# A change to a kernel

A Trainium2 kernel in raw Bass for eight cores. Each change is traced through the code before it is run; then its result is given, and at the end why.

## The inputs

From the reference program:

~~~python
kernel_name = 'mk_seq_preln_d1_jaxref_2048_707b64'
~~~

The reference program's inputs, by name, type and shape, before any split over the cores:

~~~text
L0_attn_x: float32 [4, 2048, 2048]
L0_attn_Wq: float32 [2048, 2048]
L0_attn_Wk: float32 [2048, 2048]
L0_attn_Wv: float32 [2048, 2048]
L0_attn_Wo: float32 [2048, 2048]
L0_attn_rms_w: float32 [2048]
L0_ffn_W1: float32 [8192, 2048]
L0_ffn_W2: float32 [2048, 8192]
L0_ffn_W3: float32 [8192, 2048]
~~~

## The kernel

This version passes the check below. Parts that the changes do not touch are left out, as marked.

~~~python
import itertools
import math
from contextlib import ExitStack
import numpy as np
import concourse.bass as bass
import concourse.mybir as mybir
from concourse.bass_utils import run_bass_kernel_spmd
F32 = mybir.dt.float32
BF16 = mybir.dt.bfloat16
AF = mybir.ActivationFunctionType
ALU = mybir.AluOpType
D = 2048
NH = 16
T = 1024
NTC = 8
C = 128
EPS = 1e-5
W2SCALE = 1.0 / math.sqrt(8192.0)
def _slopes():
    start = 2.0 ** (-(2.0 ** (-(math.log2(NH) - 3))))
    s = np.array([start * start ** i for i in range(NH)], dtype=np.float64)
    return np.exp(-s)
def _popcount_parity(a):
    v = a.copy()
    out = np.zeros_like(v)
    while v.any():
        out ^= (v & 1)
        v >>= 1
    return out
def rotary_tables(t0):
    freq = (1.0 / 1024.0) ** np.linspace(0.0, 1.0, 32)
    theta = np.arange(t0, t0 + T, dtype=np.float64)[:, None] * freq[None, :]
    theta = theta.reshape(NTC, C, 32).transpose(1, 0, 2).reshape(C, NTC * 32)
    return np.cos(theta).astype(np.float32), np.sin(theta).astype(np.float32)
# ... lines 35 to 61 left out
def tile_lhsT(W):
    K, M = W.shape
    nk, nm = K // 128, M // 128
    t = W.reshape(nk, 128, nm, 128).transpose(2, 1, 0, 3)
    return np.ascontiguousarray(t.reshape(nm, 128, nk * 128))
def tile_rhs(W):
    return np.ascontiguousarray(W.reshape(16, 128, 4, 512).transpose(2, 1, 0, 3).reshape(4, 128, 16 * 512))
def bitrev5(x):
    r = 0
    for b in range(5):
        r |= ((x >> b) & 1) << (4 - b)
    return r
class Sems:
    def __init__(self, nc):
        self.nc = nc
        self.by_name = {}
    def __call__(self, name):
        if name not in self.by_name:
            self.by_name[name] = self.nc.alloc_semaphore(name)
        return self.by_name[name]
ORDER5 = [bitrev5(i) for i in range(32)]
MORDER = [2 * q for q in ORDER5] + [2 * q + 1 for q in ORDER5]
LEVELS = (16, 8, 4, 2, 1)
PAIRS_A_STEP = 4
W2_RING = 8
W2_EARLY = 4
S_FIRST = 20
# ... lines 89 to 112 left out
    by_step, at = [], 0
    for mi in range(64):
        upto = at
# ... lines 116 to 118 left out
        at = upto
    by_step.append(range(at, len(pairs)))
    return pairs, by_step, slot_of, ended_by
PAIRS, PAIRS_BY_STEP, SLOT_OF, ENDED_BY = butterfly_plan()
# ... lines 123 to 133 left out
    upto = {}
# ... lines 135 to 138 left out
OUT_TILES, TILES_UPTO = out_tiles()
def ahead(g, p, kind):
    if g == 0 and p < 3:
        return p + 3 * kind
    return 40 * g + 2 * p + kind
def own(g, m, kind):
    return 40 * g + 16 + 3 * m + kind
def outward(t, n):
    return 160 + 4 * t + n
def evacuation_counts():
    by_vector, by_scalar = [], []
    for g in range(4):
        for p in range(8):
            by_vector += [1, 1]
            by_scalar += [1, 0] if g or p > 2 else [1, 1] if p == 0 else [1, 0] if p == 1 else [0, 0]
        for m in range(8):
            by_vector += [1, 0, 1]
            by_scalar += [1, 1, 1]
    by_vector += [1] * 32
    by_scalar += [0] * 32
    return list(itertools.accumulate(by_vector)), list(itertools.accumulate(by_scalar))
VECTOR_READ, SCALAR_READ = evacuation_counts()
def turn_ahead(g, p):
    return 24 * g + p
def turn_own(g, m, q):
    return 24 * g + 8 + 2 * m + q
def build_program():
    nc = bass.Bass("TRN2", target_bir_lowering=False)
    s = Sems(nc)
    x_h = nc.dram_tensor("x", [T, D], F32, kind="ExternalInput")
    xa_h = nc.dram_tensor("xa", [T, D], F32, kind="ExternalInput")
    wq_h = nc.dram_tensor("wq_t", [4, 128, 8192], F32, kind="ExternalInput")
    wk_h = nc.dram_tensor("wk_t", [4, 128, 8192], F32, kind="ExternalInput")
    wv_h = nc.dram_tensor("wv_t", [4, 128, 8192], F32, kind="ExternalInput")
    wo_h = nc.dram_tensor("wo_t", [4, 128, 8192], F32, kind="ExternalInput")
    w1_h = nc.dram_tensor("w1_t", [64, 128, 2048], F32, kind="ExternalInput")
    w3_h = nc.dram_tensor("w3_t", [64, 128, 2048], F32, kind="ExternalInput")
    w2_h = nc.dram_tensor("w2_t", [4, 32, 128, 1024], F32, kind="ExternalInput")
    tables_h = nc.dram_tensor("tables", [128, 1024], F32, kind="ExternalInput")
    small_h = nc.dram_tensor("small", [128, 160], F32, kind="ExternalInput")
    rmsr_h = nc.dram_tensor("rms_rows", [4, 128, 512], F32, kind="ExternalInput")
    dm_h = nc.dram_tensor("dmask", [4, 128, 512], F32, kind="ExternalInput")
    qd_h = nc.dram_tensor("qdec", [4, 128, 512], F32, kind="ExternalInput")
    out_h = nc.dram_tensor("out", [T, D], F32, kind="ExternalOutput")
    xp_hbm = nc.dram_tensor("xp_s", [NTC, 128, D], F32, kind="Internal")
    def place(name, cols, dtype, at):
        with ExitStack() as st:
            if at:
                st.enter_context(nc.sbuf_tensor(f"under_{name}", [128, at // 2], BF16))
            return st.enter_context(nc.sbuf_tensor(name, [128, cols], dtype))
    def bank(name, cols, dtype, at):
        with ExitStack() as st:
            if at:
                st.enter_context(nc.psum_tensor(f"under_{name}", [128, at * 512], F32))
            return st.enter_context(nc.psum_tensor(name, [128, cols], dtype))
    xln = place("xln", 16 * T, BF16, 0)
    OT = place("OT", 16 * T, BF16, 32768)
    xlna = place("xlna", 16 * T, BF16, 65536)
    slotC, slotD, slotA, slotB = [place(f"slot{n}", 8192, BF16, 98304 + 16384 * i) for i, n in enumerate("CDAB")]
    slotE = place("slotE", 8192, BF16, 167936)
    WK, WV, WQ = (slotA, slotD, slotB, slotE), (slotB, slotE, slotC, slotA), (slotC, slotA, slotD, slotB)
    WO = [xlna[:, 0:8192], xlna[:, 8192:16384], slotC[:, :], slotD[:, :]]
    xland = [place(f"xland{i}", D, F32, 40960 + 8192 * i) for i in range(2)]
    xn = [place(f"xn{i}", D, BF16, 57344 + 4096 * i) for i in range(2)]
    tables = place("tables_s", 1024, F32, 163840)
    cosm, sinm, cosp, sinp = [tables[:, 256 * i:256 * (i + 1)] for i in range(4)]
    ktok = [place(f"ktok{i}", 512, BF16, 184320 + 1024 * i) for i in range(2)]
    vtok = [place(f"vtok{i}", 512, BF16, 186368 + 1024 * i) for i in range(2)]
    vdec = [place(f"vdec{i}", 512, BF16, 188416 + 1024 * i) for i in range(2)]
    qtok = place("qtok", 512, BF16, 190464)
# ... lines 209 to 231 left out
    orstd = place("orstd", NTC, F32, 211968)
    xs = [place(f"xs{i}", D, F32, at) for i, at in enumerate((167936, 131072, 139264, 147456))]
# ... lines 234 to 243 left out
    pP = [bank(f"pP{i}", 512, F32, i) for i in range(3)]
    pA = bank("pA", 512, F32, 3)
    pS = bank("pS", 512, F32, 6)
    pO = bank("pO", 512, F32, 7)
    pX = [bank(f"pX{i}", 1024, BF16, 4 + i) for i in range(2)]
    pg = [bank("pg0", T, F32, 6), bank("pg1", T, F32, 2)]
    pl = [bank("pl0", T, F32, 0), bank("pl1", T, F32, 4)]
    p8 = [bank(f"p8_{i}", 512, F32, i) for i in range(8)]
    def w2_tile(mblk, d, p):
        if mblk == 0 and d == 1 and p >= W2_RING:
            return xln[:, (p - W2_RING) * 512:(p - W2_RING + 1) * 512]
        return w2ring[p % W2_RING][:, d * 512:(d + 1) * 512]
    HALF = [slice(0, 512), slice(512, 1024)]
    HEAD = [slice(h * 128, (h + 1) * 128) for h in range(4)]
    def quarter(n):
        return slice(n * 512, (n + 1) * 512)
    def col(k, half):
        return slice(k * T + half * 512, k * T + (half + 1) * 512)
    def row(k):
        return slice(k * T, (k + 1) * T)
    def of_chunk(k, tc):
        return slice(k * T + tc * 128, k * T + (tc + 1) * 128)
    def o_cell(h, tc):
        at = ((h // 4 * NTC + tc) * 4 + h % 4) * 128
        return slice(at, at + 128)
    def rotated_part(t):
        return t[:, :].rearrange("p (x d) -> p x d", d=64)[:, :, 0:32]
    def passed_part(t):
        return t[:, :].rearrange("p (x d) -> p x d", d=64)[:, :, 32:64]
    def sync_program(e):
        def load_x(n):
            if n >= 2:
                e.wait_ge(s("ln1_normed"), n - 1)
            src = xa_h if n < 8 else x_h
            e.dma_start(out=xland[n % 2][:, :], in_=src.ap()[n % 8 * 128:(n % 8 + 1) * 128, :]
                        ).then_inc(s(f"x_landed{n % 2}"), 16)
        def load_tables(g):
            if g:
                e.wait_ge(s("masked"), 8 * g)
                e.wait_ge(s("q_decayed"), 8 * g)
                e.wait_ge(s("o_copied"), 8 * g)
            e.dma_start(out=dms[:, :], in_=dm_h.ap()[g]).then_inc(s("masks_landed"), 16)
            e.dma_start(out=qds[:, :], in_=qd_h.ap()[g]).then_inc(s("masks_landed"), 16)
            e.dma_start(out=rmss[:, :], in_=rmsr_h.ap()[g]).then_inc(s("masks_landed"), 16)
        def turn_qk(i):
            g, m = i // 8, i % 8
            if i:
                e.wait_ge(s("scored"), i)
                e.wait_ge(s("q_decayed"), i)
            e.wait_ge(s("rotated"), turn_own(g, m, 0) + 1)
            e.wait_ge(s("proj_act"), SCALAR_READ[own(g, m, 0)])
            e.dma_start_transpose(out=qkT[:, 512:1024].rearrange("p (h t) -> p h t", h=4), in_=ktok[m % 2][:, :]
                                  ).then_inc(s("qk_placed"), 16)
            e.wait_ge(s("rotated"), turn_own(g, m, 1) + 1)
            e.wait_ge(s("proj_act"), SCALAR_READ[own(g, m, 2)])
            e.dma_start_transpose(out=qkT[:, 0:512].rearrange("p (h t) -> p h t", h=4), in_=qtok[:, :]
                                  ).then_inc(s("qk_placed"), 16)
        def turn_o(i):
            e.wait_ge(s("o_copied"), i + 1)
            at = i * 512
            e.dma_start_transpose(out=OT[:, at:at + 512].rearrange("p (h t) -> p h t", h=4), in_=otok[:, :]
                                  ).then_inc(s("o_placed"), 16)
        for n in range(10):
            load_x(n)
            if n == 7:
                load_tables(0)
        for g in range(4):
            if g:
                turn_qk(8 * g - 1)
                turn_o(8 * g - 2)
                turn_o(8 * g - 1)
                load_tables(g)
            for m in range(8):
                if m >= 1:
                    turn_qk(8 * g + m - 1)
                if m >= 2:
                    turn_o(8 * g + m - 2)
        turn_qk(31)
        turn_o(30)
        turn_o(31)
        for gi in range(128):
            if gi == 0:
                e.wait_ge(s("gate_mm"), 1)
            elif gi >= 4:
                e.wait_ge(s("w2_combined"), gi - 3)
            e.dma_start(out=w2land[gi % 4][:, :], in_=w2_h.ap()[gi // 32, gi % 32]).then_inc(s(f"w2_landed{gi % 4}"), 16)
        for i in range(8):
            e.wait_ge(s(f"out_stored{i}"), 16 * 4)
    def gpsimd_program(e):
        def load_piece(src, block, c, dst, name):
            cut = slice(c * 2048, (c + 1) * 2048)
            e.dma_start(out=dst[:, cut], in_=src.ap()[block][:, cut]).then_inc(s(name), 16)
        def load_next(g, x):
            if g == 0 and 1 <= x <= 4:
                load_piece(wq_h, 0, x - 1, WQ[0], "wq_landed")
            if g and x < 4:
                if x == 0:
                    e.wait_ge(s("proj_mm"), own(g - 1, 7, 0) + 1)
                load_piece(wq_h, g, x, WQ[g], "wq_landed")
            first = 5 if g == 0 else 4
            if x == first and g:
                e.wait_ge(s("proj_mm"), own(g - 1, 7, 2) + 1)
            if g < 3 and first <= x < first + 4:
                load_piece(wk_h, g + 1, x - first, WK[g + 1], "wk_landed")
            if g < 3 and first + 4 <= x < first + 8:
                load_piece(wv_h, g + 1, x - first - 4, WV[g + 1], "wv_landed")
            if g == 3 and 4 <= x < 8:
                load_piece(wo_h, 2, x - 4, WO[2], "wo_landed2")
            if g == 3 and 8 <= x < 12:
                load_piece(wo_h, 3, x - 8, WO[3], "wo_landed3")
            if g == 3 and x == 8:
                e.wait_ge(s("proj_mm"), ahead(3, 7, 1) + 1)
            if g == 3 and 8 <= x < 12:
                load_piece(wo_h, 0, x - 8, WO[0], "wo_landed0")
            if g == 3 and 12 <= x < 16:
                load_piece(wo_h, 1, x - 12, WO[1], "wo_landed1")
        def rotate(n, j, dst):
            e.wait_ge(s("proj_vec"), VECTOR_READ[j])
            c, r = rotc[n % 2], rots[n % 2]
            c = c[:, :].rearrange("p (h s d) -> p h s d", h=4, s=2)
            r = r[:, :].rearrange("p (h s d) -> p h s d", h=4, s=2)
            o = dst[:, :].rearrange("p (h s d) -> p h s d", h=4, s=2)
            e.tensor_add(o[:, :, 0, 0:32], c[:, :, 0, :], r[:, :, 1, :])
            e.tensor_sub(o[:, :, 1, 0:32], c[:, :, 1, :], r[:, :, 0, :]).then_inc(s("rotated"), 1)
        def carry(g, u):
            e.wait_ge(s("state_updated"), 15 * g + u + 1)
            if u >= 7:
                i = 8 * g + u - 7
                if i:
                    e.wait_ge(s("o_mm"), i)
                e.tensor_copy(state_bf[:, :], state[:, :]).then_inc(s("state_cast"), 1)
            if u < 14:
                e.tensor_mul(state[:, :].rearrange("p (h d) -> p h d", h=4), state[:, :].rearrange("p (h d) -> p h d", h=4),
                             r128s[:, 4 * g:4 * g + 4].unsqueeze(2).broadcast_to([128, 4, 128])
                             ).then_inc(s("state_decayed"), 1)
        e.wait_ge(s("small_landed"), 16)
        e.wait_ge(s("tables_landed"), 16)
        for c in range(4):
            load_piece(wk_h, 0, c, WK[0], "wk_landed")
        for c in range(4):
            load_piece(wv_h, 0, c, WV[0], "wv_landed")
        for g in range(4):
            for p in range(8):
                x = 16 * g + p
                if p == 0 and g:
                    carry(g - 1, 14)
                load_next(g, p)
                if p >= 2:
# ... lines 392 to 417 left out
        for mi in range(64):
            if mi == 0:
                e.wait_ge(s("proj_mm"), outward(3, 3) + 1)
            elif mi == 1:
                e.wait_ge(s("xp_stored0"), 16 * 2)
                e.wait_ge(s("ln2_normed"), 5)
            else:
                e.wait_ge(s("gate_mm"), mi - 1)
            e.dma_start(out=wb1[mi % 2][:, :], in_=w1_h.ap()[MORDER[mi]]).then_inc(s(f"w1_landed{mi % 2}"), 16)
            if mi >= 2:
                e.wait_ge(s("lin_mm"), mi - 1)
            e.dma_start(out=wb3[mi % 2][:, :], in_=w3_h.ap()[MORDER[mi]]).then_inc(s(f"w3_landed{mi % 2}"), 16)
    def tensor_program(e):
        def project(j, lhs, rhs):
            if j >= 3:
                e.wait_ge(s("proj_vec"), VECTOR_READ[j - 3])
                e.wait_ge(s("proj_act"), SCALAR_READ[j - 3])
            for k in range(16):
                mm = e.matmul(pP[j % 3][:, :], lhs(k), rhs[:, quarter(k)], start=(k == 0), stop=(k == 15))
            mm.then_inc(s("proj_mm"), 1)
        def turn_normed(tag, n, src):
            e.wait_ge(s(f"{tag}_normed"), n + 1)
            for half in range(2):
                if n:
                    e.wait_ge(s(f"{tag}_placed"), 2 * n - 1 + half)
                for k in range(8):
                    t = e.transpose(pX[half][:, k * 128:(k + 1) * 128], src[:, (8 * half + k) * 128:(8 * half + k + 1) * 128],
                                    idents[:, :])
                t.then_inc(s(f"{tag}_turned"), 1)
        def score(i):
            e.wait_ge(s("qk_placed"), 32 * (i + 1))
            if i:
                e.wait_ge(s("masked"), i)
            for h in range(4):
                mm = e.matmul(pS[:, HEAD[h]], qkT[:, (4 + h) * 128:(5 + h) * 128], qkT[:, HEAD[h]], start=True, stop=True)
            mm.then_inc(s("scored"), 1)
        def attend(i):
            g, m = i // 8, i % 8
            e.wait_ge(s("masked"), i + 1)
            e.wait_ge(s("q_decayed"), i + 1)
            e.wait_ge(s("state_cast"), i + 1)
            if i:
                e.wait_ge(s("o_copied"), i)
            for h in range(4):
                e.matmul(pO[:, HEAD[h]], stil[:, HEAD[h]], vtok[m % 2][:, HEAD[h]], start=True, stop=False)
                mm = e.matmul(pO[:, HEAD[h]], qdT[:, HEAD[h]], state_bf[:, HEAD[h]], start=False, stop=True)
            mm.then_inc(s("o_mm"), 1)
        def add_to_state(g, u):
            if u < 8:
                e.wait_ge(s("rotated"), turn_ahead(g, u) + 1)
                e.wait_ge(s("proj_act"), SCALAR_READ[ahead(g, u, 0)])
                e.wait_ge(s("proj_vec"), VECTOR_READ[ahead(g, u, 1)])
            else:
                e.wait_ge(s("v_decayed"), 7 * g + u - 7)
                e.wait_ge(s("rotated"), turn_own(g, u - 8, 0) + 1)
                e.wait_ge(s("proj_act"), SCALAR_READ[own(g, u - 8, 0)])
            if 15 * g + u:
                e.wait_ge(s("state_updated"), 15 * g + u)
            for h in range(4):
                mm = e.matmul(pA[:, HEAD[h]], ktok[u % 2][:, HEAD[h]], vdec[u % 2][:, HEAD[h]], start=True, stop=True)
            mm.then_inc(s("state_mm"), 1)
        e.wait_ge(s("small_landed"), 16)
        turn_normed("ln1", 0, xn[0])
        turn_normed("ln1", 1, xn[1])
        e.wait_ge(s("wk_landed"), 64)
        for p in range(3):
            e.wait_ge(s("ln1_placed"), 2 * (p + 1))
            project(ahead(0, p, 0), lambda k: xlna[:, of_chunk(k, p)], WK[0])
            if p == 0:
                turn_normed("ln1", 2, xn[0])
        e.wait_ge(s("wv_landed"), 64)
        for p in range(3):
            project(ahead(0, p, 1), lambda k: xlna[:, of_chunk(k, p)], WV[0])
            if p == 0:
                turn_normed("ln1", 3, xn[1])
            else:
                add_to_state(0, p - 1)
        for g in range(4):
            for p in range(0 if g else 3, 8):
                if g == 0:
                    e.wait_ge(s("ln1_placed"), 2 * (p + 1))
                if p == 0:
                    e.wait_ge(s("wk_landed"), 64 * (g + 1))
                project(ahead(g, p, 0), lambda k: xlna[:, of_chunk(k, p)], WK[g])
                if g and p == 1:
                    attend(8 * g - 1)
                if p:
                    add_to_state(g, p - 1)
                if g == 0:
                    turn_normed("ln1", p + 1, xn[(p + 1) % 2])
                if p == 0:
                    e.wait_ge(s("wv_landed"), 64 * (g + 1))
                project(ahead(g, p, 1), lambda k: xlna[:, of_chunk(k, p)], WV[g])
                if g and p == 0:
                    score(8 * g - 1)
            for m in range(8):
                i = 8 * g + m
                if g == 0:
                    e.wait_ge(s("ln1_placed"), 2 * (8 + m + 1))
                project(own(g, m, 0), lambda k: xln[:, of_chunk(k, m)], WK[g])
                if m == 0:
                    add_to_state(g, 7)
                project(own(g, m, 1), lambda k: xln[:, of_chunk(k, m)], WV[g])
                if m >= 1:
                    score(i - 1)
                if g == 0 and m < 7:
                    turn_normed("ln1", 9 + m, xn[(9 + m) % 2])
                if m == 0:
                    e.wait_ge(s("wq_landed"), 64 * (g + 1))
                project(own(g, m, 2), lambda k: xln[:, of_chunk(k, m)], WQ[g])
                if m >= 1:
                    attend(i - 1)
                    add_to_state(g, 8 + m - 1)
        for t in range(8):
            for n in range(4):
                if t == 0:
                    e.wait_ge(s(f"wo_landed{n}"), 64)
                if n == 0:
                    e.wait_ge(s("o_placed"), 16 * (24 + t + 1))
                project(outward(t, n), lambda h: OT[:, o_cell(h, t)], WO[n])
                if t == 0 and n == 1:
                    score(31)
                if t == 0 and n == 2:
                    attend(31)
                if t and n == 2:
                    turn_normed("ln2", t - 1, xn2[(t - 1) % 2])
        def gate(mi, half):
            for k in range(16):
                mm = e.matmul(pg[mi % 2][:, HALF[half]], wb1[mi % 2][:, k * 128:(k + 1) * 128],
                              xln[:, col(k, half)], start=(k == 0), stop=(k == 15))
            return mm
        def lin(mi, half):
            for k in range(16):
                mm = e.matmul(pl[mi % 2][:, HALF[half]], wb3[mi % 2][:, k * 128:(k + 1) * 128],
                              xln[:, col(k, half)], start=(k == 0), stop=(k == 15))
            return mm
# ... lines 554 to 556 left out
        e.wait_ge(s("w3_landed0"), 16)
        e.wait_ge(s("proj_vec"), VECTOR_READ[outward(7, 2)])
        lin(0, 0)
        turn_normed("ln2", 7, xn2[1])
# ... lines 561 to 563 left out
        def hadamard(mi):
            e.wait_ge(s("gated"), mi + 1)
            e.matmul(pg[mi % 2][:, HALF[0]], H128s[:, :], htmp[mi % 2][:, HALF[0]], start=True, stop=True)
            e.matmul(pg[mi % 2][:, HALF[1]], H128s[:, :], htmp[mi % 2][:, HALF[1]], start=True,
                     stop=True).then_inc(s("had_mm"), 1)
        for mi in range(1, 64):
# ... lines 570 to 573 left out
            else:
                e.wait_ge(s("proj_vec"), VECTOR_READ[outward(7, 3)])
            for k in range(16):
                for half in range(2):
                    mm = e.matmul(pg[par][:, HALF[half]], wb1[par][:, k * 128:(k + 1) * 128],
                                  xln[:, col(k, half)], start=(k == 0), stop=(k == 15))
            mm.then_inc(s("gate_mm"), 1)
            hadamard(mi - 1)
            e.wait_ge(s(f"w3_landed{par}"), 16 * (mi // 2 + 1))
            if mi >= 2:
                e.wait_ge(s("gated"), mi - 1)
            for k in range(16):
                for half in range(2):
                    mm = e.matmul(pl[par][:, HALF[half]], wb3[par][:, k * 128:(k + 1) * 128],
                                  xln[:, col(k, half)], start=(k == 0), stop=(k == 15))
            mm.then_inc(s("lin_mm"), 1)
        def out_mm(mblk, at, tc):
            d, p = OUT_TILES[mblk][at]
            hs = SLOT_OF[2 * p + d] * T + tc * 128
            return e.matmul(p8[tc][:, :], hid[:, hs:hs + 128], w2_tile(mblk, d, p), start=(at == 0), stop=(at == 63))
        def tile_ready(mblk, at):
            d, p = OUT_TILES[mblk][at]
            e.wait_ge(s("w2_combined"), 32 * mblk + p + 1)
            if mblk == 0:
                e.wait_ge(s("butterflies"), ENDED_BY[2 * p + d])
        for mblk in range(4):
            for at in range(4):
                tile_ready(mblk, at)
            for tc in ((6, 7, 0, 1, 4, 5, 2, 3) if mblk == 0 else range(8)):
# ... lines 603 to 612 left out
                for at in range(4):
                    mm = out_mm(mblk, at, tc)
                    if tc == (3 if mblk == 0 else 7):
                        mm.then_inc(s("out_tiles"), 1)
            for at in range(4, 60):
                tile_ready(mblk, at)
                for tc in range(8):
                    mm = out_mm(mblk, at, tc)
                mm.then_inc(s("out_tiles"), 1)
            for at in range(60, 64):
                tile_ready(mblk, at)
            for tc in range(8):
                for at in range(60, 64):
                    mm = out_mm(mblk, at, tc)
                    if tc == 7:
                        mm.then_inc(s("out_tiles"), 1)
                    elif at == 63:
                        mm.then_inc(s("out_banks"), 1)
    def scalar_program(e):
        def root(tag, n):
            e.wait_ge(s(f"{tag}_aggr"), n + 1)
            if n >= 2:
                e.wait_ge(s(f"{tag}_normed"), n - 1)
            e.activation(out=lg[n % 2][:, :], in_=mv[n % 2][:, 1:2], func=AF.Ln, bias=eps_sb[:, :]).then_inc(s(f"{tag}_log"), 1)
            e.wait_ge(s(f"{tag}_log"), n + 1)
            e.activation(out=rstd[n % 2][:, :], in_=lg[n % 2][:, :], func=AF.Exp, scale=-0.5).then_inc(s(f"{tag}_rstd"), 1)
        def place_normed(tag, n, dst, tc):
            for half in range(2):
                e.wait_ge(s(f"{tag}_turned"), 2 * n + half + 1)
                e.activation(out=dst[:, :].rearrange("p (k t) -> p k t", t=T)[:, 8 * half:8 * half + 8, tc * 128:(tc + 1) * 128],
                             in_=pX[half][:, :].rearrange("p (k t) -> p k t", t=128), func=AF.Copy
                             ).then_inc(s(f"{tag}_placed"), 1)
        def pass_part(j, dst):
            e.wait_ge(s("proj_vec"), VECTOR_READ[j])
            e.activation(out=passed_part(dst), in_=passed_part(pP[j % 3]), func=AF.Copy).then_inc(s("proj_act"), 1)
        def copy_v(j, i):
            e.wait_ge(s("proj_mm"), j + 1)
            if i >= 2:
                e.wait_ge(s("o_mm"), i - 1)
            e.activation(out=vtok[i % 2][:, :], in_=pP[j % 3][:, :], func=AF.Copy).then_inc(s("proj_act"), 1)
        def load_x_again(t):
            if t == 0:
                e.wait_ge(s("proj_mm"), own(3, 7, 0) + 1)
            elif t < 4:
                e.wait_ge(s("proj_mm"), own(3, 7, 2) + 1)
            else:
                e.wait_ge(s(f"xp_stored{t % 4}"), 16 * (t // 4))
                e.wait_ge(s("ln2_normed"), t - 3)
            e.dma_start(out=xs[t % 4][:, :], in_=x_h.ap()[t * 128:(t + 1) * 128, :]).then_inc(s(f"x_again{t % 4}"), 16)
        def load_x(n):
            e.wait_ge(s("ln1_normed"), n - 1)
            e.dma_start(out=xland[n % 2][:, :], in_=x_h.ap()[(n - 8) * 128:(n - 7) * 128, :]
                        ).then_inc(s(f"x_landed{n % 2}"), 16)
        def rms_root(t):
            e.wait_ge(s("rms_mean"), t + 1)
            e.activation(out=olg[:, t:t + 1], in_=oms[:, t:t + 1], func=AF.Ln, bias=eps_sb[:, :]).then_inc(s("rms_log"), 1)
            e.wait_ge(s("rms_log"), t + 1)
            e.activation(out=orstd[:, t:t + 1], in_=olg[:, t:t + 1], func=AF.Exp, scale=-0.5).then_inc(s("rms_rstd"), 1)
        e.dma_start(out=small[:, :], in_=small_h.ap()).then_inc(s("small_landed"), 16)
        e.dma_start(out=tables[:, :], in_=tables_h.ap()).then_inc(s("tables_landed"), 16)
        e.wait_ge(s("eps_set"), 1)
        root("ln1", 0)
        root("ln1", 1)
        place_normed("ln1", 0, xlna, 0)
        place_normed("ln1", 1, xlna, 1)
        root("ln1", 2)
        pass_part(ahead(0, 0, 0), ktok[0])
        place_normed("ln1", 2, xlna, 2)
        pass_part(ahead(0, 1, 0), ktok[1])
        root("ln1", 3)
        place_normed("ln1", 3, xlna, 3)
        e.wait_ge(s("state_mm"), 1)
        pass_part(ahead(0, 2, 0), ktok[0])
        root("ln1", 4)
        for g in range(4):
            for p in range(0 if g else 3, 8):
                if p >= 2:
                    e.wait_ge(s("state_mm"), 15 * g + p - 1)
# ... lines 691 to 722 left out
        for t in range(8):
            if t < 7:
                load_x_again(t + 1)
            e.wait_ge(s("proj_vec"), VECTOR_READ[outward(t, 3)])
            e.dma_start(out=xp_hbm.ap()[t], in_=xs[t % 4][:, :]).then_inc(s(f"xp_stored{t % 4}"), 16)
            root("ln2", t)
            place_normed("ln2", t, xln, t)
        def keep_hidden(mi):
            e.wait_ge(s("had_mm"), mi + 1)
            e.activation(out=hid[:, row(MORDER[mi])], in_=pg[mi % 2][:, :], func=AF.Copy,
                         scale=W2SCALE).then_inc(s("hid_evac"), 1)
        for mi in range(64):
            par = mi % 2
            e.wait_ge(s("gate_mm"), mi + 1)
            if mi >= 2:
                e.wait_ge(s("gated"), mi - 1)
            e.activation(out=gsil[par][:, :], in_=pg[par][:, :], func=AF.Silu).then_inc(s("silu"), 1)
            if mi == 1:
                for i in range(4):
# ... lines 742 to 748 left out
        for mblk in range(4):
            for tc in range(8):
                if mblk:
                    e.wait_ge(s(f"out_stored{tc}"), 16 * mblk)
                e.dma_start(out=xpb[tc], in_=xp_hbm.ap()[tc][:, quarter(mblk)]).then_inc(s(f"xp_loaded{tc}"), 16)
            for tc in range(8):
                e.wait_ge(s("out_added"), mblk * 8 + tc + 1)
                e.dma_start(out=out_h.ap()[tc * 128:(tc + 1) * 128, quarter(mblk)], in_=xpb[tc]).then_inc(s(f"out_stored{tc}"), 16)
    def vector_program(e):
        def measure(tag, n, src, part):
            return e.bn_stats(mom[n % 2][:, 6 * part:6 * part + 6], src[:, quarter(part)])
        def gather_moments(tag, n):
            e.wait_ge(s(f"{tag}_measured"), n + 1)
            e.bn_aggr(mv[n % 2][:, :], mom[n % 2][:, :]).then_inc(s(f"{tag}_aggr"), 1)
        def norm(tag, n, dst, src):
            e.wait_ge(s(f"{tag}_rstd"), n + 1)
            if n >= 2:
                e.wait_ge(s(f"{tag}_turned"), 2 * n - 2)
            e.tensor_scalar(dst[:, :], src[:, :], mv[n % 2][:, 0:1], rstd[n % 2][:, :], ALU.subtract, ALU.mult
                            ).then_inc(s(f"{tag}_normed"), 1)
        def measure_x(n):
            e.wait_ge(s(f"x_landed{n % 2}"), 16 * (n // 2 + 1))
            for part in range(3):
                measure("ln1", n, xland[n % 2], part)
            measure("ln1", n, xland[n % 2], 3).then_inc(s("ln1_measured"), 1)
            gather_moments("ln1", n)
        def norm_x(n):
            norm("ln1", n, xn[n % 2], xland[n % 2])
        def rotary_products(n, j, cos, sin, tc):
            e.wait_ge(s("proj_mm"), j + 1)
            if n >= 2:
                e.wait_ge(s("rotated"), n - 1)
            src = rotated_part(pP[j % 3])
            for dst, tab in ((rotc[n % 2], cos), (rots[n % 2], sin)):
                mul = e.tensor_mul(dst[:, :].rearrange("p (x d) -> p x d", d=32), src,
                                   tab[:, tc * 32:(tc + 1) * 32].unsqueeze(1).broadcast_to([128, 8, 32]))
            mul.then_inc(s("proj_vec"), 1)
        def decay_v(g, x, src):
            return e.tensor_mul(vdec[x % 2][:, :].rearrange("p (h d) -> p h d", h=4), src[:, :].rearrange("p (h d) -> p h d", h=4),
                                kds[:, 4 * g:4 * g + 4].unsqueeze(2).broadcast_to([128, 4, 128]))
        def decay_v_ahead(g, p):
            j = ahead(g, p, 1)
            e.wait_ge(s("proj_mm"), j + 1)
            if p >= 2:
                e.wait_ge(s("state_mm"), 15 * g + p - 1)
            elif g:
                e.wait_ge(s("state_mm"), 15 * g)
            decay_v(g, p, pP[j % 3]).then_inc(s("proj_vec"), 1)
        def decay_v_own(g, m):
            e.wait_ge(s("proj_act"), SCALAR_READ[own(g, m, 1)])
            e.wait_ge(s("state_mm"), 15 * g + 8 + m - 1)
            decay_v(g, m, vtok[m % 2]).then_inc(s("v_decayed"), 1)
        def update_state(g, u):
            e.wait_ge(s("state_mm"), 15 * g + u + 1)
            if u == 0:
                if g:
                    e.wait_ge(s("state_cast"), 8 * g)
                e.tensor_copy(state[:, :], pA[:, :]).then_inc(s("state_updated"), 1)
            else:
                e.wait_ge(s("state_decayed"), 14 * g + u)
                e.tensor_add(state[:, :], state[:, :], pA[:, :]).then_inc(s("state_updated"), 1)
        def decay_q(i):
            e.wait_ge(s("qk_placed"), 32 * (i + 1))
            if i:
                e.wait_ge(s("o_mm"), i)
            if i % 8 == 0:
                e.wait_ge(s("masks_landed"), 48 * (i // 8 + 1))
            e.tensor_mul(qdT[:, :], qkT[:, 0:512], qds[:, :]).then_inc(s("q_decayed"), 1)
        def mask(i):
            e.wait_ge(s("scored"), i + 1)
            if i:
                e.wait_ge(s("o_mm"), i)
            e.tensor_mul(stil[:, :], pS[:, :], dms[:, :]).then_inc(s("masked"), 1)
        def keep_o(i):
            g, m = i // 8, i % 8
            e.wait_ge(s("o_mm"), i + 1)
            if i:
                e.wait_ge(s("o_placed"), 16 * i)
            e.bn_stats(omom[:, 24 * m + 6 * g:24 * m + 6 * g + 6], pO[:, :])
            e.tensor_mul(otok[:, :], pO[:, :], rmss[:, :]).then_inc(s("o_copied"), 1)
        def mean_square_o(t):
            e.wait_ge(s("o_copied"), 24 + t + 1)
            e.bn_aggr(omv[:, 2 * t:2 * t + 2], omom[:, 24 * t:24 * t + 24]).then_inc(s("rms_aggr"), 1)
            e.wait_ge(s("rms_aggr"), t + 1)
            e.scalar_tensor_tensor(oms[:, t:t + 1], omv[:, 2 * t:2 * t + 1], omv[:, 2 * t:2 * t + 1], omv[:, 2 * t + 1:2 * t + 2],
                                   ALU.mult, ALU.add).then_inc(s("rms_mean"), 1)
        e.memset(eps_sb[:, :], EPS).then_inc(s("eps_set"), 1)
        for n in range(3):
            measure_x(n)
            norm_x(n)
        e.wait_ge(s("small_landed"), 16)
        e.wait_ge(s("tables_landed"), 16)
        rotary_products(turn_ahead(0, 0), ahead(0, 0, 0), cosp, sinp, 0)
        rotary_products(turn_ahead(0, 1), ahead(0, 1, 0), cosp, sinp, 1)
# ... lines 843 to 889 left out
        def measure_sum(t, n):
            e.wait_ge(s("proj_vec"), VECTOR_READ[outward(t, n)])
            m = measure("ln2", t, xs[t % 4], n)
            if n == 3:
                m.then_inc(s("ln2_measured"), 1)
        for t in range(8):
            for n in range(4):
                j = outward(t, n)
                if n == 0:
                    e.wait_ge(s("rms_rstd"), t + 1)
                    e.wait_ge(s(f"x_again{t % 4}"), 16 * (t // 4 + 1))
                e.wait_ge(s("proj_mm"), j + 1)
                e.scalar_tensor_tensor(xs[t % 4][:, quarter(n)], pP[j % 3][:, :], orstd[:, t:t + 1], xs[t % 4][:, quarter(n)],
                                       ALU.mult, ALU.add).then_inc(s("proj_vec"), 1)
                if t == 0 and n == 0:
                    decay_q(31)
                if t == 0 and n == 1:
                    mask(31)
                if t == 0 and n == 2:
                    keep_o(31)
                    mean_square_o(7)
                if t and n == 0:
                    norm("ln2", t - 1, xn2[(t - 1) % 2], xs[(t - 1) % 4])
                if n:
                    measure_sum(t, n - 1)
# ... lines 915 to 917 left out
        def butterfly(n):
            a, b, to_a, to_b, step = PAIRS[n]
            e.wait_ge(s("hid_evac"), step + 1)
            if n:
                e.wait_ge(s("butterflies"), n)
            e.tensor_add(hid[:, row(to_a)], hid[:, row(a)], hid[:, row(b)])
            e.tensor_sub(hid[:, row(to_b)], hid[:, row(a)], hid[:, row(b)]).then_inc(s("butterflies"), 1)
        def combine(gi):
            mblk, p = gi // 32, gi % 32
            e.wait_ge(s(f"w2_landed{gi % 4}"), 16 * (gi // 4 + 1))
            if mblk == 0 and p < W2_EARLY:
                e.wait_ge(s("gate_mm" if p < 2 else "lin_mm"), 63)
            elif mblk == 0 and p < W2_RING:
                e.wait_ge(s("lin_mm"), 64)
# ... lines 932 to 1000 left out
    for core in range(8):
# ... lines 1002 to 1009 left out
def kernel(**inputs):
    in_maps = host_prep(inputs)
    nc = build_program()
    res = run_bass_kernel_spmd(nc, in_maps, core_ids=list(range(8)))
    out = np.empty((4, 2048, D), dtype=np.float32)
    for core in range(8):
        b, half = core // 2, core % 2
        out[b, half * T:(half + 1) * T, :] = res.results[core]["out"]
    return out
~~~

## The check

Each version is built for the chip and then run in the instruction-level simulator with its race detector on. The run must end, and the outputs must be finite and agree with the reference within bounds. A version can fail by a data race, a semaphore race, a deadlock, NaN or inf, wrong values, a read of memory that it has not written, or a refusal by the build. The simulator fills memory that was never written with NaN and refuses most reads of bytes that still belong to an earlier tile.

## Change 1, to the kernel above

~~~diff
--- before.py
+++ after.py
@@ -162,6 +162,10 @@
     return 24 * g + p
 def turn_own(g, m, q):
     return 24 * g + 8 + 2 * m + q
+def row_buffer(n):
+    return n % 3 if n < 9 else (n - 9) % 2
+def row_landed(n):
+    return sum(row_buffer(q) == row_buffer(n) for q in range(n + 1))
 def build_program():
     nc = bass.Bass("TRN2", target_bir_lowering=False)
     s = Sems(nc)
@@ -198,7 +202,7 @@
     slotE = place("slotE", 8192, BF16, 167936)
     WK, WV, WQ = (slotA, slotD, slotB, slotE), (slotB, slotE, slotC, slotA), (slotC, slotA, slotD, slotB)
     WO = [xlna[:, 0:8192], xlna[:, 8192:16384], slotC[:, :], slotD[:, :]]
-    xland = [place(f"xland{i}", D, F32, 40960 + 8192 * i) for i in range(2)]
+    xland = [place(f"xland{i}", D, F32, at) for i, at in enumerate((40960, 49152, 32768))]
     xn = [place(f"xn{i}", D, BF16, 57344 + 4096 * i) for i in range(2)]
     tables = place("tables_s", 1024, F32, 163840)
     cosm, sinm, cosp, sinp = [tables[:, 256 * i:256 * (i + 1)] for i in range(4)]
@@ -253,6 +257,12 @@
         if mblk == 0 and d == 1 and p >= W2_RING:
             return xln[:, (p - W2_RING) * 512:(p - W2_RING + 1) * 512]
         return w2ring[p % W2_RING][:, d * 512:(d + 1) * 512]
+    def proj_bank(j):
+        if j < 3:
+            return pP[j]
+        if j < 5:
+            return (pS, pO)[j - 3]
+        return pP[(j + 1) % 3]
     HALF = [slice(0, 512), slice(512, 1024)]
     HEAD = [slice(h * 128, (h + 1) * 128) for h in range(4)]
     def quarter(n):
@@ -272,11 +282,15 @@
         return t[:, :].rearrange("p (x d) -> p x d", d=64)[:, :, 32:64]
     def sync_program(e):
         def load_x(n):
-            if n >= 2:
-                e.wait_ge(s("ln1_normed"), n - 1)
+            if n >= 3:
+                e.wait_ge(s("ln1_normed"), n - 2)
+            if n == 3:
+                e.wait_ge(s("wk_landed3"), 16)
+            if n == 4:
+                e.wait_ge(s("wv_landed2"), 16)
             src = xa_h if n < 8 else x_h
-            e.dma_start(out=xland[n % 2][:, :], in_=src.ap()[n % 8 * 128:(n % 8 + 1) * 128, :]
-                        ).then_inc(s(f"x_landed{n % 2}"), 16)
+            e.dma_start(out=xland[row_buffer(n)][:, :], in_=src.ap()[n % 8 * 128:(n % 8 + 1) * 128, :]
+                        ).then_inc(s(f"x_landed{row_buffer(n)}"), 16)
         def load_tables(g):
             if g:
                 e.wait_ge(s("masked"), 8 * g)
@@ -332,7 +346,7 @@
     def gpsimd_program(e):
         def load_piece(src, block, c, dst, name):
             cut = slice(c * 2048, (c + 1) * 2048)
-            e.dma_start(out=dst[:, cut], in_=src.ap()[block][:, cut]).then_inc(s(name), 16)
+            e.dma_start(out=dst[:, cut], in_=src.ap()[block][:, cut]).then_inc(s(f"{name}{c}"), 16)
         def load_next(g, x):
             if g == 0 and 1 <= x <= 4:
                 load_piece(wq_h, 0, x - 1, WQ[0], "wq_landed")
@@ -348,15 +362,15 @@
             if g < 3 and first + 4 <= x < first + 8:
                 load_piece(wv_h, g + 1, x - first - 4, WV[g + 1], "wv_landed")
             if g == 3 and 4 <= x < 8:
-                load_piece(wo_h, 2, x - 4, WO[2], "wo_landed2")
+                load_piece(wo_h, 2, x - 4, WO[2], "wo2_landed")
             if g == 3 and 8 <= x < 12:
-                load_piece(wo_h, 3, x - 8, WO[3], "wo_landed3")
+                load_piece(wo_h, 3, x - 8, WO[3], "wo3_landed")
             if g == 3 and x == 8:
                 e.wait_ge(s("proj_mm"), ahead(3, 7, 1) + 1)
             if g == 3 and 8 <= x < 12:
-                load_piece(wo_h, 0, x - 8, WO[0], "wo_landed0")
+                load_piece(wo_h, 0, x - 8, WO[0], "wo0_landed")
             if g == 3 and 12 <= x < 16:
-                load_piece(wo_h, 1, x - 12, WO[1], "wo_landed1")
+                load_piece(wo_h, 1, x - 12, WO[1], "wo1_landed")
         def rotate(n, j, dst):
             e.wait_ge(s("proj_vec"), VECTOR_READ[j])
             c, r = rotc[n % 2], rots[n % 2]
@@ -376,12 +390,11 @@
                 e.tensor_mul(state[:, :].rearrange("p (h d) -> p h d", h=4), state[:, :].rearrange("p (h d) -> p h d", h=4),
                              r128s[:, 4 * g:4 * g + 4].unsqueeze(2).broadcast_to([128, 4, 128])
                              ).then_inc(s("state_decayed"), 1)
-        e.wait_ge(s("small_landed"), 16)
-        e.wait_ge(s("tables_landed"), 16)
         for c in range(4):
             load_piece(wk_h, 0, c, WK[0], "wk_landed")
         for c in range(4):
             load_piece(wv_h, 0, c, WV[0], "wv_landed")
+        e.wait_ge(s("small_landed"), 16)
         for g in range(4):
             for p in range(8):
                 x = 16 * g + p
@@ -428,13 +441,19 @@
                 e.wait_ge(s("lin_mm"), mi - 1)
             e.dma_start(out=wb3[mi % 2][:, :], in_=w3_h.ap()[MORDER[mi]]).then_inc(s(f"w3_landed{mi % 2}"), 16)
     def tensor_program(e):
-        def project(j, lhs, rhs):
-            if j >= 3:
-                e.wait_ge(s("proj_vec"), VECTOR_READ[j - 3])
-                e.wait_ge(s("proj_act"), SCALAR_READ[j - 3])
-            for k in range(16):
-                mm = e.matmul(pP[j % 3][:, :], lhs(k), rhs[:, quarter(k)], start=(k == 0), stop=(k == 15))
-            mm.then_inc(s("proj_mm"), 1)
+        def project_piece(j, c, lhs, rhs):
+            for k in range(4 * c, 4 * c + 4):
+                mm = e.matmul(proj_bank(j)[:, :], lhs(k), rhs[:, quarter(k)], start=(k == 0), stop=(k == 15))
+            if c == 3:
+                mm.then_inc(s("proj_mm"), 1)
+        def project(j, lhs, rhs, landed=None, upto=0):
+            if j >= 5:
+                e.wait_ge(s("proj_vec"), VECTOR_READ[j - 3 if j >= 8 else j - 5])
+                e.wait_ge(s("proj_act"), SCALAR_READ[j - 3 if j >= 8 else j - 5])
+            for c in range(4):
+                if landed:
+                    e.wait_ge(s(f"{landed}{c}"), upto)
+                project_piece(j, c, lhs, rhs)
         def turn_normed(tag, n, src):
             e.wait_ge(s(f"{tag}_normed"), n + 1)
             for half in range(2):
@@ -479,35 +498,47 @@
         e.wait_ge(s("small_landed"), 16)
         turn_normed("ln1", 0, xn[0])
         turn_normed("ln1", 1, xn[1])
-        e.wait_ge(s("wk_landed"), 64)
+        def first(p, kind, c):
+            e.wait_ge(s(f"{'wv' if kind else 'wk'}_landed{c}"), 16)
+            e.wait_ge(s("ln1_placed"), 2 * (p + 1))
+            project_piece(ahead(0, p, kind), c, lambda k: xlna[:, of_chunk(k, p)], (WV if kind else WK)[0])
+        first(0, 0, 0)
+        first(0, 0, 1)
+        first(1, 0, 0)
+        first(1, 0, 1)
+        turn_normed("ln1", 2, xn[0])
+        for c in range(2, 4):
+            first(0, 0, c)
+            first(1, 0, c)
+        for c in range(4):
+            first(2, 0, c)
+        first(0, 1, 0)
+        first(1, 1, 0)
+        first(0, 1, 1)
+        first(1, 1, 1)
+        turn_normed("ln1", 3, xn[1])
+        first(0, 1, 2)
+        first(1, 1, 2)
+        e.wait_ge(s("proj_vec"), VECTOR_READ[0])
+        e.wait_ge(s("proj_act"), SCALAR_READ[0])
+        for c in range(3):
+            first(2, 1, c)
         for p in range(3):
-            e.wait_ge(s("ln1_placed"), 2 * (p + 1))
-            project(ahead(0, p, 0), lambda k: xlna[:, of_chunk(k, p)], WK[0])
-            if p == 0:
-                turn_normed("ln1", 2, xn[0])
-        e.wait_ge(s("wv_landed"), 64)
-        for p in range(3):
-            project(ahead(0, p, 1), lambda k: xlna[:, of_chunk(k, p)], WV[0])
-            if p == 0:
-                turn_normed("ln1", 3, xn[1])
-            else:
-                add_to_state(0, p - 1)
+            first(p, 1, 3)
+        add_to_state(0, 0)
+        add_to_state(0, 1)
         for g in range(4):
             for p in range(0 if g else 3, 8):
                 if g == 0:
                     e.wait_ge(s("ln1_placed"), 2 * (p + 1))
-                if p == 0:
-                    e.wait_ge(s("wk_landed"), 64 * (g + 1))
-                project(ahead(g, p, 0), lambda k: xlna[:, of_chunk(k, p)], WK[g])
+                project(ahead(g, p, 0), lambda k: xlna[:, of_chunk(k, p)], WK[g], "wk_landed" if p == 0 else None, 16 * (g + 1))
                 if g and p == 1:
                     attend(8 * g - 1)
                 if p:
                     add_to_state(g, p - 1)
                 if g == 0:
                     turn_normed("ln1", p + 1, xn[(p + 1) % 2])
-                if p == 0:
-                    e.wait_ge(s("wv_landed"), 64 * (g + 1))
-                project(ahead(g, p, 1), lambda k: xlna[:, of_chunk(k, p)], WV[g])
+                project(ahead(g, p, 1), lambda k: xlna[:, of_chunk(k, p)], WV[g], "wv_landed" if p == 0 else None, 16 * (g + 1))
                 if g and p == 0:
                     score(8 * g - 1)
             for m in range(8):
@@ -522,19 +553,15 @@
                     score(i - 1)
                 if g == 0 and m < 7:
                     turn_normed("ln1", 9 + m, xn[(9 + m) % 2])
-                if m == 0:
-                    e.wait_ge(s("wq_landed"), 64 * (g + 1))
-                project(own(g, m, 2), lambda k: xln[:, of_chunk(k, m)], WQ[g])
+                project(own(g, m, 2), lambda k: xln[:, of_chunk(k, m)], WQ[g], "wq_landed" if m == 0 else None, 16 * (g + 1))
                 if m >= 1:
                     attend(i - 1)
                     add_to_state(g, 8 + m - 1)
         for t in range(8):
             for n in range(4):
-                if t == 0:
-                    e.wait_ge(s(f"wo_landed{n}"), 64)
                 if n == 0:
                     e.wait_ge(s("o_placed"), 16 * (24 + t + 1))
-                project(outward(t, n), lambda h: OT[:, o_cell(h, t)], WO[n])
+                project(outward(t, n), lambda h: OT[:, o_cell(h, t)], WO[n], f"wo{n}_landed" if t == 0 else None, 16)
                 if t == 0 and n == 1:
                     score(31)
                 if t == 0 and n == 2:
@@ -644,12 +671,12 @@
                              ).then_inc(s(f"{tag}_placed"), 1)
         def pass_part(j, dst):
             e.wait_ge(s("proj_vec"), VECTOR_READ[j])
-            e.activation(out=passed_part(dst), in_=passed_part(pP[j % 3]), func=AF.Copy).then_inc(s("proj_act"), 1)
+            e.activation(out=passed_part(dst), in_=passed_part(proj_bank(j)), func=AF.Copy).then_inc(s("proj_act"), 1)
         def copy_v(j, i):
             e.wait_ge(s("proj_mm"), j + 1)
             if i >= 2:
                 e.wait_ge(s("o_mm"), i - 1)
-            e.activation(out=vtok[i % 2][:, :], in_=pP[j % 3][:, :], func=AF.Copy).then_inc(s("proj_act"), 1)
+            e.activation(out=vtok[i % 2][:, :], in_=proj_bank(j)[:, :], func=AF.Copy).then_inc(s("proj_act"), 1)
         def load_x_again(t):
             if t == 0:
                 e.wait_ge(s("proj_mm"), own(3, 7, 0) + 1)
@@ -660,24 +687,24 @@
                 e.wait_ge(s("ln2_normed"), t - 3)
             e.dma_start(out=xs[t % 4][:, :], in_=x_h.ap()[t * 128:(t + 1) * 128, :]).then_inc(s(f"x_again{t % 4}"), 16)
         def load_x(n):
-            e.wait_ge(s("ln1_normed"), n - 1)
-            e.dma_start(out=xland[n % 2][:, :], in_=x_h.ap()[(n - 8) * 128:(n - 7) * 128, :]
-                        ).then_inc(s(f"x_landed{n % 2}"), 16)
+            e.wait_ge(s("ln1_normed"), n - 1 if n > 10 else n - 2)
+            e.dma_start(out=xland[row_buffer(n)][:, :], in_=x_h.ap()[(n - 8) * 128:(n - 7) * 128, :]
+                        ).then_inc(s(f"x_landed{row_buffer(n)}"), 16)
         def rms_root(t):
             e.wait_ge(s("rms_mean"), t + 1)
             e.activation(out=olg[:, t:t + 1], in_=oms[:, t:t + 1], func=AF.Ln, bias=eps_sb[:, :]).then_inc(s("rms_log"), 1)
             e.wait_ge(s("rms_log"), t + 1)
             e.activation(out=orstd[:, t:t + 1], in_=olg[:, t:t + 1], func=AF.Exp, scale=-0.5).then_inc(s("rms_rstd"), 1)
         e.dma_start(out=small[:, :], in_=small_h.ap()).then_inc(s("small_landed"), 16)
-        e.dma_start(out=tables[:, :], in_=tables_h.ap()).then_inc(s("tables_landed"), 16)
         e.wait_ge(s("eps_set"), 1)
         root("ln1", 0)
+        e.dma_start(out=tables[:, :], in_=tables_h.ap()).then_inc(s("tables_landed"), 16)
         root("ln1", 1)
         place_normed("ln1", 0, xlna, 0)
         place_normed("ln1", 1, xlna, 1)
         root("ln1", 2)
+        place_normed("ln1", 2, xlna, 2)
         pass_part(ahead(0, 0, 0), ktok[0])
-        place_normed("ln1", 2, xlna, 2)
         pass_part(ahead(0, 1, 0), ktok[1])
         root("ln1", 3)
         place_normed("ln1", 3, xlna, 3)
@@ -767,18 +794,18 @@
             e.tensor_scalar(dst[:, :], src[:, :], mv[n % 2][:, 0:1], rstd[n % 2][:, :], ALU.subtract, ALU.mult
                             ).then_inc(s(f"{tag}_normed"), 1)
         def measure_x(n):
-            e.wait_ge(s(f"x_landed{n % 2}"), 16 * (n // 2 + 1))
+            e.wait_ge(s(f"x_landed{row_buffer(n)}"), 16 * row_landed(n))
             for part in range(3):
-                measure("ln1", n, xland[n % 2], part)
-            measure("ln1", n, xland[n % 2], 3).then_inc(s("ln1_measured"), 1)
+                measure("ln1", n, xland[row_buffer(n)], part)
+            measure("ln1", n, xland[row_buffer(n)], 3).then_inc(s("ln1_measured"), 1)
             gather_moments("ln1", n)
         def norm_x(n):
-            norm("ln1", n, xn[n % 2], xland[n % 2])
+            norm("ln1", n, xn[n % 2], xland[row_buffer(n)])
         def rotary_products(n, j, cos, sin, tc):
             e.wait_ge(s("proj_mm"), j + 1)
             if n >= 2:
                 e.wait_ge(s("rotated"), n - 1)
-            src = rotated_part(pP[j % 3])
+            src = rotated_part(proj_bank(j))
             for dst, tab in ((rotc[n % 2], cos), (rots[n % 2], sin)):
                 mul = e.tensor_mul(dst[:, :].rearrange("p (x d) -> p x d", d=32), src,
                                    tab[:, tc * 32:(tc + 1) * 32].unsqueeze(1).broadcast_to([128, 8, 32]))
@@ -793,7 +820,7 @@
                 e.wait_ge(s("state_mm"), 15 * g + p - 1)
             elif g:
                 e.wait_ge(s("state_mm"), 15 * g)
-            decay_v(g, p, pP[j % 3]).then_inc(s("proj_vec"), 1)
+            decay_v(g, p, proj_bank(j)).then_inc(s("proj_vec"), 1)
         def decay_v_own(g, m):
             e.wait_ge(s("proj_act"), SCALAR_READ[own(g, m, 1)])
             e.wait_ge(s("state_mm"), 15 * g + 8 + m - 1)
@@ -899,7 +926,7 @@
                     e.wait_ge(s("rms_rstd"), t + 1)
                     e.wait_ge(s(f"x_again{t % 4}"), 16 * (t // 4 + 1))
                 e.wait_ge(s("proj_mm"), j + 1)
-                e.scalar_tensor_tensor(xs[t % 4][:, quarter(n)], pP[j % 3][:, :], orstd[:, t:t + 1], xs[t % 4][:, quarter(n)],
+                e.scalar_tensor_tensor(xs[t % 4][:, quarter(n)], proj_bank(j)[:, :], orstd[:, t:t + 1], xs[t % 4][:, quarter(n)],
                                        ALU.mult, ALU.add).then_inc(s("proj_vec"), 1)
                 if t == 0 and n == 0:
                     decay_q(31)
~~~

### Trace

1. The diff, in order.
- `row_buffer`, `row_landed`: rows 0..8 rotate over three buffers, later rows over two.
- `xland`: third buffer at byte 32768, inside OT.
- `proj_bank`: j<3 in pP[j], j=3 in pS, j=4 in pO, then `pP[(j + 1) % 3]`.
- Sync `load_x`: waits use n-2; rows 3 and 4 also wait on weight pieces.
- `load_piece`: one semaphore per piece; wo names changed.
- GpSimd start: the tables wait is removed and the small wait follows the loads.
- `project` is split into pieces; waits are j-3 for j>=8 and j-5 for 5..7.
- Tensor start: six projections interleaved through `first`.
- Later projections take per-piece waits.
- Scalar: `proj_bank` reads, the tables load after root 0, `place_normed` 2 before `pass_part` 0, and new `load_x` waits.
- Vector: `row_buffer` and `proj_bank` replace the modulo indices.

2. Row buffers: is any overwritten early? Row 3 reuses buffer 0 and waits `ln1_normed` 1; row 8 reuses buffer 2 and waits 6, which is row 5 normed. Row 9 is `(9 - 9) % 2 = 0`, previous user row 6, wait 7. Row 10 is buffer 1, previous user row 7, and the scalar wait is n-2 = 8. Row 11 is buffer 0, previous user row 9, wait n-1 = 10. Row 15 reuses row 13's buffer after 14. Each count covers the previous reader.

3. Landing counts: `x_landed0` serves rows 0,3,6,9,11,13,15; row 9 waits 64. `x_landed2` serves 2,5,8, so row 8 waits 48. Each reload is issued only after the previous row was normed, hence after its landing wait, so two loads never fill one count together.

4. Does buffer 2 collide with OT? Bytes 32768..40959 are OT columns 0..4095, written by `turn_o(0)` to `turn_o(7)`. `turn_o(0)` waits `o_copied` 1. That needs the own projections of chunk 0, which wait `ln1_placed` 18, hence row 8 placed, hence normed. Row 8 is the last user of buffer 2, so this closes. Placements in the left-out lines are not judged.

5. Per-piece semaphores: initial wk piece c brings `wk_landed{c}` to 16, and `first` waits 16. Group 1 reaches 32 and `project(..., 16 * (g + 1))` waits 32. The wo semaphores get one load each and wait 16. Names match: `wo{n}_landed{c}` on both sides. The wk pieces for group 1 start at x = 5; the GpSimd work before that is partly left out, so its ordering is not asserted here.

6. Removed GpSimd tables wait: the printed GpSimd code reads rotc, rots, state and r128s. The tables are read by `rotary_products` on Vector, which still waits `tables_landed`. The scalar issue after `root("ln1", 0)` depends only on row 0's moments, so no cycle appears there.

7. Tensor start by hand. `turn_normed` 0 and 1, then j=0 and j=1 pieces 0,1 in banks 0 and 1, then turn 2, which needs `ln1_normed` 3. Vector does norm 0..2 before its first rotary product, so no wait on j=0 stands in the way. Scalar now places row 2 before `pass_part` j=0, and `first(2, 0, c)` waits `ln1_placed` 6, consistent with that move. Turn 3 needs norm 3 from Vector lines left out, so its exact position is unseen.

8. Bank reuse there: j=3 in bank 6, j=4 in bank 7, both first uses. j=5 is `pP[0]`, preceded by waits `VECTOR_READ[0]` = 1 and `SCALAR_READ[0]` = 1. Interleaved groups sit in different banks, and the Trainium skill's PSUM page says a first matmul clears bits only in its own bank, so partial sums survive. Increments of `proj_mm` occur at c=3, in order j=0,1,2,3,4,5.

9. Middle trips: j=6 is pP[1], previous user j=1, wait index j-5 = 1. j=7 is pP[2], index 2. j=8 is pP[0], previous user j=5, index 5. From there the period is three. `score(0)` writes pS only after `qk_placed` 32, which follows own projections whose cumulative `proj_vec` waits pass j=4. Closed.

10. Last trips: who else writes the pP banks? For j >= 5 the bank is now (j+1)%3. `outward(7, n)` is 188..191, so banks are 189%3=0, 190%3=1, 191%3=2, 192%3=0. Before the change they were 2,0,1,2. Hence `outward(7, 3)`, j=191, moved from bank 2 to bank 0.

11. The next users: `pl = [bank("pl0", T, F32, 0), ...]` covers banks 0 and 1; pg1 covers 2 and 3. Tensor issues `e.wait_ge(s("proj_vec"), VECTOR_READ[outward(7, 2)])`, then `lin(0, 0)`, writing `pl[0][:, HALF[0]]`, which is bank 0. The wait proves the Vector read of j=190 finished, not the read of j=191. Formerly banks 0 and 1 held 189 and 190, so it sufficed; the wait for `outward(7, 3)` stands later, guarding pg1 at mi = 1.

12. Does anything else order the j=191 read before `lin(0, 0)`? The reader is `scalar_tensor_tensor(xs[...], proj_bank(j)[:, :], ...)` at t=7, n=3, whose increment is `VECTOR_READ[191]`. `w3_landed0` comes from a load after `proj_mm` of `outward(3, 3)`, which is no help. `turn_normed("ln2", 7, xn2[1])`, which would require the final row's norm and so that read, comes after `lin(0, 0)`. Earlier on the queue, `turn_normed("ln2", 6, ...)` needs only norm 6, which Vector issues at t=7, n=0. Lines 554 to 556 before it are left out; the explicit wait for `outward(7, 2)` printed after them would have no purpose if they already waited for j=191.

13. Tensor program order completes the j=191 matmuls before `lin(0, 0)`, but the Vector read starts only after them. So a Tensor write and a Vector read of bank 0, all partitions, have no edge between them. The skill's PSUM page says two engines on one bank and quadrant must be kept apart by semaphores, since the hardware does not arbitrate.

14. Weighing: the start-up rewrite and the row buffers close on printed waits. The shifted rotation leaves the hand-off from j=191 to pl0 unguarded on every schedule, even where the gate matmuls would usually give Vector time to finish. A race detector is expected to report it; the forecast is a data race in PSUM bank 0.

Verdict before the run: it fails with a data race (chance of passing: 4 in 100).

### Result

The version failed with a data race.

~~~text
PsumBankConflict: PSUM bank conflict (core 0): DVE READ(pP0) and the earlier PE WRITE(pl0) both use PSUM bank 0, partitions 0-31, and nothing orders them: the earlier instruction is PE instruction #4084 and engine DVE is only synchronized with PE instructions through #4064.
Prior Instruction I-5127 :  PE Matmult out=[dt.float32@pl0_set:[[1024, 128], [1, 512]]] in=[dt.bfloat16@xln_set+3072:[[16384, 128], [1, 512]], dt.bfloat16@wb3_0_set+384:[[2048, 128], [1, 128]]] start_tensor_calc=False stop_tensor_calc=False tile_size=(128, 128) tile_position=(0, 0) 
Current Instruction I-14637 : DVE TensorScalarPtr out=[dt.float32@xs3_set+1536:[[2048, 128], [1, 512]]] in=[dt.float32@pP0_set:[[512, 128], [1, 512]], dt.float32@orstd_set+7:[[8, 128], [1, 1]], dt.float32@xs3_set+1536:[[2048, 128], [1, 512]]] op0=AluOpType.mult reverse0=False op1=AluOpType.add reverse1=False apply_transpose=False is_tensor_scalar_addr=False is_scalar_tensor_tensor=True is_tensor_tensor_scan=False negate_second_output=False  update:S[proj_vec]++1
~~~

## Trying a fix

Steps 11 to 13 found this fault. PE #4084, `I-5127`, is a `lin(0, 0)` matmul into `pl0_set`. DVE `I-14637` reads `pP0_set` into `xs3_set+1536`, which is j=191. The wait must name `outward(7, 3)`, which keeps the shifted rotation and start-up.

~~~diff
--- before.py
+++ after.py
@@ -583,5 +583,5 @@
         gate(0, 0)
         e.wait_ge(s("w3_landed0"), 16)
-        e.wait_ge(s("proj_vec"), VECTOR_READ[outward(7, 2)])
+        e.wait_ge(s("proj_vec"), VECTOR_READ[outward(7, 3)])
         lin(0, 0)
         turn_normed("ln2", 7, xn2[1])
~~~

The count now includes the Vector read of j=191, and the earlier reads of banks 1 and 2. What Vector needs from Tensor precedes the wait in Tensor's program, and the transposes of row 7 come later, so no cycle appears. `pg1` already waits for `outward(7, 3)`. The remaining risk is a second conflict in left-out lines that this stop hid; the printed hand-offs give no sign of one. Chance of passing: 91 in 100.

The patched version passed the check.

The run confirms that waiting for `outward(7, 3)` before `lin(0, 0)` orders the pair and adds no deadlock; the patched version was not run on a chip. The patch cures the fault and keeps the whole change. It gives up the overlap of `lin(0, 0)` with the Vector read of j = 191, which in the changed version is the fault itself, and the later wait for `outward(7, 3)` at `mi == 1` is redundant. The rotation in `proj_bank` is another place to mend.

## Why change 1 failed

The deciding rule is in the message and on the Trainium skill's PSUM page: two engines on one bank and quadrant need a semaphore between them. Before the change, the wait on j = 190 covered both banks of `pl0`, and the later wait guarded j = 191's bank. The page says the hardware neither arbitrates nor stalls, so overlapping accesses would raise `PSUM_COLLISION` and could return wrong data; not run on a chip.

The trace in hindsight. The forecast was right, by the real cause. Steps 10 to 12 decided it, and their bank numbers hold.

Step 6 is false in "depends only on row 0's moments": the tables load also follows `e.wait_ge(s("eps_set"), 1)`, which Vector's memset meets, so its "no cycle" stands.

Step 12 inferred what lines 554 to 556 do not contain; the report settles that they do not order the read of j = 191. Its "needs only norm 6" is too strong: `turn_normed` for row 6 also waits `ln2_placed` 11 and 12, row 5 placed, but that does not reach the read of j = 191 either, so the conclusion stands. Steps 4, 5 and 7 left unprinted lines unjudged, and the patched version passing the check shows no fault there in the simulator.

To carry over. When a change shifts which PSUM bank a rotating projection index uses, recompute the banks of the last few indices and check, for each bank that the next phase takes over, that the phase's first write to it is ordered after the bank's final reader.
